# A change to a kernel

A Trainium2 kernel in raw Bass. Each change is traced through the code before it is run; then its result is given, and at the end why.

## The reference

~~~python
import numpy as np
import jax
import jax.numpy as jnp
def _softmax(x, axis=-1):
    return jax.nn.softmax(x, axis=axis)
def _gelu(x):
    return jax.nn.gelu(x, approximate=True)
def _silu(x):
    return jax.nn.silu(x)
def _sigmoid(x):
    return jax.nn.sigmoid(x)
def _layernorm(x, axis=-1, eps=1e-05):
    m = jnp.mean(x, axis=axis, keepdims=True)
    v = jnp.var(x, axis=axis, keepdims=True)
    return (x - m) / jnp.sqrt(v + eps)
def _scatter_add(tgt, idx, src, axis=0):
    return tgt.at[idx].add(src)
def _segment_sum(src, seg, n):
    return jax.ops.segment_sum(src, seg, n)
kernel_name = 'mk_adj_resnorm_d1_adj_r2_20b569'
def setup_inputs(seed: int=0):
    np.random.seed(seed)
    _w = jnp.asarray
    def _rec_inputs():
        import jax
        import jax.numpy as jnp
        _gk = jax.random.key(seed)
        x = 0.0002141 + 1 * jax.random.normal(jax.random.fold_in(_gk, 1), (8192, 128), jnp.float32)
        _a = jax.random.bernoulli(jax.random.fold_in(_gk, 2), 0.000976562, (8192, 8192))
        _a = jnp.logical_or(_a, jnp.swapaxes(_a, -1, -2))
        _a = jnp.logical_or(_a, jnp.eye(8192, dtype=bool))
        adj = _a.astype(jnp.int32)
        return (x, adj)
    x, adj = _rec_inputs()
    def _L0_gnn_setup():
        import jax, jax.numpy as jnp
        import numpy as np
        N, IN_DIM, OUT_DIM, K = (3072, 128, 32, 4)
        NEG_SLOPE = 0.2
        key = jax.random.key(seed)
        k1, k2, k3, k4 = jax.random.split(key, 4)
        h = jax.random.normal(k1, (N, IN_DIM), dtype=jnp.float32)
        adj = jax.random.randint(k2, (N, N), 0, 2, dtype=jnp.int32)
        W = jax.random.normal(k3, (OUT_DIM * K, IN_DIM), dtype=jnp.float32) * (1.414 / np.sqrt(IN_DIM))
        a = jax.random.normal(k4, (K, 2 * OUT_DIM), dtype=jnp.float32) * (1.414 / np.sqrt(OUT_DIM))
        return {'h': h, 'adj': adj, 'W': W, 'a': a}
    _L0_gnn_all = _L0_gnn_setup()
    _L0_gnn_in = {k: v for k, v in _L0_gnn_all.items() if k in ('W', 'a')}
    del _L0_gnn_all
    return {'x': x, 'adj': adj, 'L0_gnn_W': _L0_gnn_in['W'], 'L0_gnn_a': _L0_gnn_in['a']}
def reference(x, adj, L0_gnn_W, L0_gnn_a):
    import jax
    import jax.numpy as jnp
    def _L0_gnn_ref(h, adj, W, a):
        import jax, jax.numpy as jnp
        import numpy as np
        N, IN_DIM, OUT_DIM, K = (3072, 128, 32, 4)
        NEG_SLOPE = 0.2
        n = h.shape[0]
        Wh = (h @ W.T).reshape(n, K, OUT_DIM).transpose(1, 0, 2)
        a1 = a[:, :OUT_DIM]
        a2 = a[:, OUT_DIM:]
        score_src = jnp.einsum('knd,kd->kn', Wh, a1)[:, :, None]
        score_dst = jnp.einsum('knd,kd->kn', Wh, a2)[:, None, :]
        e = jax.nn.leaky_relu(score_src + score_dst, NEG_SLOPE)
        e = jnp.where((adj == 0)[None, :, :], -jnp.inf, e)
        alpha = jax.nn.softmax(e, axis=-1)
        alpha = jnp.nan_to_num(alpha, nan=0.0)
        h_prime = jnp.einsum('kij,kjd->kid', alpha, Wh)
        return h_prime.transpose(1, 0, 2).reshape(n, K * OUT_DIM)
    x = _layernorm(x + _L0_gnn_ref(x, adj, L0_gnn_W, L0_gnn_a), axis=-1)
    return x
_drawn_inputs = setup_inputs
def setup_inputs(seed=0):
    import zlib
    import numpy as np
    out = dict(_drawn_inputs(seed))
    spreads = {}
    factors = {}
    for name, (base, spread) in spreads.items():
        noise = np.random.default_rng([zlib.crc32(name.encode()), seed]).standard_normal(out[name].shape)
        drawn = base * np.exp(spread * noise) if base else spread * noise
        out[name] = jnp.asarray(drawn.astype(out[name].dtype))
    for name, factor in factors.items():
        out[name] = (out[name] * factor).astype(out[name].dtype)
    return out
~~~

## The kernel

This version passes the check below. Parts that the changes do not touch are left out, as marked.

~~~python
from contextlib import ExitStack
import concourse.bass as bass
from concourse import mybir
def gat_layernorm(nc, x, adj, W, a, out):
    fp32, bf16, fp16, i32 = mybir.dt.float32, mybir.dt.bfloat16, mybir.dt.float16, mybir.dt.int32
    u8, i8, fp8 = mybir.dt.uint8, mybir.dt.int8, mybir.dt.float8e4
    ALU = mybir.AluOpType
    ACT = mybir.ActivationFunctionType
    AX = mybir.AxisListType
    P = 128
    N, D_IN = x.shape
    HEADS, D_OUT = a.shape[0], a.shape[1] // 2
    D_ALL = HEADS * D_OUT
    SLOPE, EPS = 0.2, 1e-5
# ... lines 15 to 66 stand in the diff
            return ctx.enter_context(nc.sbuf_tensor(name, shape, dt))
        def sem(name):
            return ctx.enter_context(nc.semaphore(name))
# ... lines 70 to 89 stand in the diff
        zeros = sb("zeros", [P, 2], bf16)
# ... lines 91 to 99 stand in the diff
        d_max = sb("d_max", [P, HEADS], fp32)
        wh_part = sb("wh_part", [P, 2 * XT], fp32)
        wh_big = sb("wh_big", [P, 2], fp32)
        sigma = sb("sigma", [P, 2], fp32)
        late = sb("late", [P, max(CHUNKS * CH, NX * ROWS + 2 * P)], fp32)
        xT = late[:, 0:NX * ROWS].rearrange("p (n r) -> p n r", n=NX)
# ... lines 106 to 112 stand in the diff
        rstd = sb("rstd", [P, IB], fp32)
        eps_t = sb("eps_t", [P, 1], fp32)
        shift = sb("shift", [P, IB], fp32)
# ... lines 116 to 132 stand in the diff
        consts_set = sem("consts_set")
        w_loaded = sem("w_loaded")
        a_set = sem("a_set")
        x_loaded = [sem(f"x_loaded{n}") for n in range(XT)]
        xT_psum = sem("xT_psum")
        xT_copied = sem("xT_copied")
        wT_psum = sem("wT_psum")
        proj_set = sem("proj_set")
        wh_psum = sem("wh_psum")
        wh_copied = sem("wh_copied")
# ... lines 143 to 150 stand in the diff
        args_set = sem("args_set")
        d_set = sem("d_set")
        exps_set = sem("exps_set")
        wide_set = sem("wide_set")
        G0_set = sem("G0_set")
        F0_set = sem("F0_set")
# ... lines 157 to 169 stand in the diff
        acc_act = sem("acc_act")
        res_loaded = sem("res_loaded")
        var_set = sem("var_set")
        low_set = sem("low_set")
        top_set = sem("top_set")
# ... lines 175 to 177 left out
        shift_set = sem("shift_set")
# ... lines 179 to 188 stand in the diff
            n = k % PLACES
            return n + (NS if n >= MIDDLE else 0), MIDDLE + k % NS
        def both(k, n):
            a, b = places(n)[0], places(k)[1]
# ... lines 193 to 201 stand in the diff
        def _(sync):
            sync.sem_inc(stored, 16 * LEAD)
            sync.dma_start(w_sb, W[:, :]).then_inc(w_loaded, 16)
            for side in range(2):
                sync.dma_start(a_col[:, side:side + 1], a[:, side * D_OUT:(side + 1) * D_OUT].rearrange("h (c o) -> h c o", o=1)
# ... lines 207 to 261 stand in the diff
            sync.wait_ge(stored, 16 * done(GROUPS))
        @block.gpsimd
        def _(pool):
# ... lines 265 to 270 left out
            nc.gpsimd.memset(identf, 0.0).then_inc(consts_set, 1)
            pool.wait_ge(consts_set, 1)
            nc.gpsimd.affine_select(out=identb[:, :], in_=identb[:, :], compare_op=ALU.not_equal, fill=1.0,
# ... lines 274 to 300 stand in the diff
                elif part == 5:
                    pool.wait_ge(top_set, 4 * g + 3)
                    pool.wait_ge(low_set, 2 * g + 2)
                    nc.gpsimd.tensor_tensor(top, top, low, ALU.add).then_inc(top_set, 1)
                elif part == 6:
                    pool.wait_ge(rden_set, g + 1)
                    nc.gpsimd.tensor_tensor(top[:, :, 0:D_OUT], top[:, :, 0:D_OUT],
                                            per_row(rden[:, :, :], D_OUT), ALU.mult).then_inc(sum_set, 1)
                else:
                    pool.wait_ge(sum_set, 2 * g + 1)
                    pool.wait_ge(res_loaded, 16 * g + 16)
                    rows_y = y[:, :, :].rearrange("p b (h c) -> p (b h) c", h=HEADS)
                    nc.gpsimd.tensor_tensor(rows_y, rows_y, top[:, :, 0:D_OUT], ALU.add).then_inc(sum_set, 1)
# ... lines 314 to 348 stand in the diff
            inverse_deviation(GROUPS - 1)
        @block.scalar
        def _(act):
            act.sem_inc(acc_act, BANKS + LEAD)
# ... lines 353 to 355 left out
            def copy_x(t):
# ... lines 357 to 359 left out
                nc.scalar.copy(xT[:, t % NX], tr[t % 2][:, :]).then_inc(xT_copied, 1)
            for t in range(XT):
# ... lines 362 to 368 stand in the diff
            nc.scalar.activation(Bv[:, :, :], Bv[:, :, :], ACT.Exp).then_inc(exps_set, 1)
            for n in range(2):
                act.wait_ge(sT_psum, n + 1)
                nc.scalar.copy(s_rows[:, n], tr[n][:, 0:P]).then_inc(s_copied, 1)
# ... lines 373 to 375 left out
            def second_part(m):
# ... lines 377 to 390 stand in the diff
                blk = unit(m)
                n = blk.stop - blk.start
                nc.scalar.copy(G[:, blk, :, 0, :], wide_G[m % NU][:, 0:n]).then_inc(G0_set, 1)
                nc.scalar.copy(F[:, blk, :, 0, :], wide_F[m % NU][:, 0:n]).then_inc(F0_set, 1)
                if m > 0:
                    second_part(m - 1)
            second_part(UNITS - 1)
# ... lines 398 to 406 stand in the diff
                    last = nc.scalar.activation(y[:, b], y[:, b], ACT.Identity, scale=rstd[:, b:b + 1],
                                                bias=shift[:, b:b + 1])
# ... lines 409 to 435 stand in the diff
            take_sums(GROUPS - 1)
            normalise(GROUPS - 1)
        @block.vector
        def _(dve):
# ... lines 440 to 447 left out
            for h in range(HEADS):
                rows = slice(h * D_OUT, (h + 1) * D_OUT)
                last = nc.vector.tensor_copy(a_blk[rows, :].rearrange("p (s h) -> p s h", s=2)[:, :, h], a_col[rows, :])
            last.then_inc(a_set, 1)
# ... lines 452 to 458 stand in the diff
                                            ALU.max, apply_absolute_value=True)
                    last = nc.vector.tensor_copy(sd[:, :, t * IB + 2 * half:t * IB + 2 * half + 2, :],
                                                 src[:, :, D_ALL:PC].rearrange("p b (s h) -> p s b h", s=2))
                last.then_inc(wh_copied, 1)
            dve.wait_ge(wh_copied, XT)
# ... lines 464 to 469 left out
            nc.vector.tensor_tensor(Bv[:, :, :], d_c, D_b, ALU.subtract).then_inc(args_set, 1)
            dve.wait_ge(dve_chain, link(nc.vector.tensor_tensor(alpha[:, :, :], s_c, D_b, ALU.add)))
# ... lines 472 to 485 left out
            def weigh(m):
                blk = unit(m)
                n = blk.stop - blk.start
                for v, to, freed in ((Bv, wide_G, G0_set), (Fv, wide_F, F0_set)):
# ... lines 490 to 492 left out
                    last = nc.vector.tensor_tensor(to[m % NU][:, 0:n], Wh[:, blk],
                                                   v[:, blk, :].unsqueeze(3).to_broadcast([P, n, HEADS, HC]), ALU.mult)
                last.then_inc(wide_set, 1)
            def leave(m):
# ... lines 497 to 499 left out
                if m >= NU:
                    dve.wait_ge(G1_set, m - NU + 1)
# ... lines 502 to 506 left out
            for m in range(UNITS):
# ... lines 508 to 510 left out
                if m == 1:
                    dve.wait_ge(sT_psum, 2)
                    dve.wait_ge(dve_chain, link(nc.vector.tensor_scalar(d_steep, d_neg, STEEP, None, ALU.mult)))
                    nc.vector.tensor_scalar(d_neg, d_neg, -1.0, None, ALU.mult).then_inc(d_set, 1)
                if m == 2:
                    dve.wait_ge(exps_set, 3)
# ... lines 517 to 556 stand in the diff
                def then(ins):
                    got[0] += 1
# ... lines 559 to 565 stand in the diff
                wait_last()
                nc.vector.reciprocal(rden[:, :, :], rden[:, :, :]).then_inc(rden_set, 1)
                for _ in range(3):
                    yield
                dve.wait_ge(sum_set, 2 * g + 2)
                for b in range(IB):
                    last = nc.vector.bn_stats(stats[:, b], y[:, b])
# ... lines 573 to 575 left out
                for b in range(IB):
                    last = nc.vector.bn_aggr(mv[:, b], stats[:, b])
                last.then_inc(dve_chain, 1)
                got[0] += 1
                wait_last()
                nc.vector.tensor_scalar(mv[:, :, 1], mv[:, :, 1], EPS, None, ALU.add).then_inc(var_set, 1)
                assert got[0] == CHAIN_STEP
                for _ in range(1):
                    yield
# ... lines 585 to 602 stand in the diff
                pass
        @block.tensor
        def _(pe):
            pe.wait_ge(consts_set, 3)
            def transpose_x(t):
# ... lines 608 to 610 left out
                for b in range(IB):
                    last = nc.tensor.transpose(tr[t % 2][:, b * P:(b + 1) * P], x_sb[:, t, b], identf)
                last.then_inc(xT_psum, 1)
            def project(t):
                pe.wait_ge(xT_copied, t + 1)
# ... lines 616 to 630 stand in the diff
                if t + 2 < XT:
                    transpose_x(t + 2)
            pe.wait_ge(wh_copied, XT)
            pe.wait_ge(xT_copied, XT)
# ... lines 635 to 659 stand in the diff
                pe.wait_ge(acc_act, done(g * BANKS + k + 1))
                nc.tensor.matmul(acc[k][:, USED:USED + 2], identb[:, :], zeros[:, :], start=True, stop=False,
                                 skip_group_check=True)
# ... lines 663 to 687 stand in the diff
            for g in range(GROUPS):
                group(g)
_INS = ["x", "adj", "L0_gnn_W", "L0_gnn_a"]
# ... lines 691 to 705 left out
~~~

## The check

Each version is built for the chip and then run in the instruction-level simulator with its race detector on. The run must end, and the outputs must be finite and agree with the reference within bounds. A version can fail by a data race, a semaphore race, a deadlock, NaN or inf, wrong values, a read of memory that it has not written, or a refusal by the build. The simulator fills memory that was never written with NaN and refuses most reads of bytes that still belong to an earlier tile.

## Change 1, to the kernel above

~~~diff
--- before.py
+++ after.py
@@ -15,52 +15,53 @@
     STEEP = 2.0 ** 40
     EXPONENT_BITS = 0x7F800000
     TINY = 1e-37
-    ONES = 0x01010101
     U, E = 2, 2
     IB = U * E
     ROWS = IB * P
     GROUPS = N // ROWS
-    QUADS = N // ROWS
     JB = N // P
+    PAIRS = JB // E
     XT = N // ROWS
-    NA = 2
-    N8 = 2
-    NS = 3
-    KEPT = 2
-    PLACES = QUADS + NS
+    CP = 8
+    NC = 2
+    CHUNK = CP * E * P
+    RINGS = HEADS // 2
+    NS = 5
+    PLACES = PAIRS + NS
     MIDDLE = PLACES // 2
     NL = 2
-    WORDS = ROWS * IB // 4
+    NT = 3
+    AHEAD = 2
+    WORDS = ROWS * E // 4
     HC = D_OUT + 1
     BP, FP = 2, 2
     LOW = 2.0 ** 11
     BC, FC = BP * HC, FP * HC
     CH = BC + FC
     CHUNKS = IB * HEADS
-    PER_BANK = 512 // CH
-    BANKS = -(-CHUNKS // PER_BANK)
-    USED = PER_BANK * CH
+    SUMS_OF = 2 * CHUNKS
+    PER_BANK = 512 // BC
+    BANKS = -(-SUMS_OF // PER_BANK)
+    USED = PER_BANK * BC
+    assert BC == FC
     PC = D_ALL + 2 * HEADS
     TJ = 512 // (HEADS * HC)
     UNITS = -(-JB // TJ)
-    NU = BANKS // 2
+    NU = 3
     NX = 4
-    TILES = [(0, 3), (1, 3), (0, 2), (1, 2), (2, 2), (3, 2), (2, 3), (3, 3)]
-    SHARES = ((2, 4, 2),)
-    def tiles(g, q):
-        first_or_last = {0: (1, 5, 2), GROUPS - 1: (3, 4, 1)}
-        n_act, n_pool, n_dve = first_or_last[g] if g in first_or_last else SHARES[q % len(SHARES)]
-        own = TILES[len(TILES) - n_dve:]
-        left = [t for t in TILES if t not in own]
-        act = [t for t in left if t[1] == 3][:n_act]
-        return act, [t for t in left if t not in act], own
-    FIRST = [(q, n) for q in range(QUADS) for n in range(IB)]
+    def tiles(t):
+        n_act = 3 if t % 8 == 5 else 2
+        every = [(e, r) for r in range(RINGS) for e in range(E)]
+        return every[:n_act], every[n_act:]
     EARLY = 4
-    early_pool = {m: FIRST[n] for n, m in enumerate(range(EARLY, UNITS))}
-    rest_first = FIRST[len(early_pool):]
-    early_act = {m: rest_first[n] for n, m in enumerate(range(EARLY, UNITS, 2))}
-    rest_first = rest_first[len(early_act):]
-    PER_QUAD = -(-len(rest_first) // (QUADS - 1))
+    FIRST = [(t, e, r) for t in range(PAIRS) for e in range(E) for r in range(RINGS)]
+    early_pool = FIRST[:30]
+    early_act = {m: FIRST[30 + n] for n, m in enumerate(range(EARLY, UNITS, 2))}
+    rest_first = FIRST[len(early_pool) + len(early_act):]
+    PER_PAIR = -(-len(rest_first) // (PAIRS - 1))
+    def first_tiles(t):
+        own = rest_first[t * PER_PAIR:(t + 1) * PER_PAIR]
+        return own[0::2], own[1::2]
     ctx = ExitStack()
     with ctx:
         def sb(name, shape, dt):
@@ -70,20 +71,15 @@
         G_words = sb("G", [P, JB, HEADS * BC], fp16)
         G = G_words[:, :, :].rearrange("p j (h s c) -> p j h s c", h=HEADS, s=BP)
         F = sb("F", [P, JB, HEADS, FP, HC], fp16)
-        s_two = sb("s_two", [P, KEPT, 2, ROWS], fp32)
-        s_own = sb("s_own", [P, 2, HEADS - KEPT, ROWS], fp32)
-        adj_t = sb("adj_t", [P, NA, IB, ROWS], i32)
-        edge = sb("edge", [P, N8, IB, ROWS], i8)
-        kept = sb("kept", [P, PLACES + NS, WORDS], i32)
-        step = sb("step", [P, NS, HEADS - KEPT, WORDS], i32)
-        rest = sb("rest", [P, NL, HEADS, WORDS], i32)
+        s_two = sb("s_two", [P, 2, RINGS, 2, ROWS], fp32)
+        edge = sb("edge", [P, NC, IB, CHUNK], i8)
+        kept = sb("kept", [P, RINGS, PLACES + NS, WORDS], i32)
+        rest = sb("rest", [P, NL, RINGS, 2, WORDS], i32)
         y = sb("y", [P, IB, D_IN], fp32)
         edge16 = edge[:, :, :, :].bitcast(bf16)
-        step_u8, step_f8, rest_f8 = (
-            t[:, :, :, :].bitcast(dt).rearrange("p n h (u i e) -> p n h u i e", u=U, e=E)
-            for t, dt in ((step, u8), (step, fp8), (rest, fp8)))
-        kept_u8, kept_f8 = (kept[:, :, :].bitcast(dt).rearrange("p n (u i e) -> p n u i e", u=U, e=E) for dt in (u8, fp8))
-        S_words = step[:, :, :, :].rearrange("p n h w -> p (n h w)").bitcast(fp32)
+        kept_u8, kept_f8 = (kept[:, :, :, :].bitcast(dt).rearrange("p r n (i e) -> p r n i e", e=E) for dt in (u8, fp8))
+        rest_f8 = rest[:, :, :, :, :].bitcast(fp8).rearrange("p n r s (i e) -> p n r s i e", e=E)
+        S_words = rest[:, :, :, :, :].rearrange("p n r s w -> p (n r s w)").bitcast(fp32)
         w_sb, identf, proj = S_words[:, 0:D_IN], S_words[:, D_IN:D_IN + P], S_words[:, D_IN + P:D_IN + P + PC]
         a_blk = sb("a_blk", [P, 2 * HEADS], fp32)
         identb = sb("identb", [P, P], bf16)
@@ -91,9 +87,8 @@
         a_col = sb("a_col", [P, 2], fp32)
         sd = sb("sd", [P, 2, JB, HEADS], fp32)
         d_steep, d_neg = sd[:, 0], sd[:, 1]
-        x_sb = kept[:, 0:XT, :].bitcast(fp32).rearrange("p t (b f) -> p t b f", b=IB)
-        s_first = y[:, :, :].rearrange("p b f -> p (b f)")
-        Bv, Fv = (s_own[:, 1, h, 0:JB * HEADS].rearrange("p (j h) -> p j h", h=HEADS) for h in range(2))
+        x_sb = kept[:, :, :, :].rearrange("p r n w -> p (r n w)")[:, 0:XT * IB * D_IN].bitcast(fp32).rearrange("p (t b f) -> p t b f", t=XT, b=IB)
+        Bv, Fv = (s_two[:, 1, r, 0, 0:JB * HEADS].rearrange("p (j h) -> p j h", h=HEADS) for r in range(2))
         alpha = sb("alpha", [P, JB, HEADS], fp32)
         beta = sb("beta", [P, JB, HEADS], fp32)
         d_part = sb("d_part", [P, HEADS], fp32)
@@ -106,7 +101,9 @@
         zs = late[:, 0:JB * HEADS].rearrange("p (j h) -> p j h", h=HEADS)
         left = late[:, JB * HEADS:JB * HEADS + NU * TJ * HEADS * HC].rearrange("p (n j h c) -> p n j h c", n=NU, h=HEADS, c=HC)
         s_rows = late[:, NX * ROWS:NX * ROWS + 2 * P].rearrange("p (n r) -> p n r", n=2)
-        acc_sb = late[:, 0:CHUNKS * CH].rearrange("p (k c) -> p k c", c=CH)
+        FIRST_AT = JB * HEADS + NU * TJ * HEADS * HC
+        s_first = (y[:, :, :].rearrange("p b f -> p (b f)"), late[:, FIRST_AT:FIRST_AT + ROWS])
+        sums_G, sums_F = (late[:, n * CHUNKS * BC:(n + 1) * CHUNKS * BC].rearrange("p (k c) -> p k c", c=BC) for n in range(2))
         rden = sb("rden", [P, IB, HEADS], fp32)
         stats = sb("stats", [P, IB, 6], fp32)
         mv = sb("mv", [P, IB, 2], fp32)
@@ -116,17 +113,16 @@
         half_t = sb("half_t", [P, IB], fp32)
         Wh = G_words[:, :, :].bitcast(fp32)[:, :, 0:HEADS * HC].rearrange("p j (h c) -> p j h c", h=HEADS)
         bank = [ctx.enter_context(nc.psum_tensor(f"bank{n}", [P, 512], fp32)) for n in range(8)]
-        acc, tr = bank[0:BANKS], bank[BANKS:8]
-        wide_G, wide_F = ([acc[2 * n + k][:, 0:TJ * HEADS * HC].rearrange("p (j h c) -> p j h c", h=HEADS, c=HC)
+        acc, pre, tr = bank[0:BANKS], bank[0:2 * NU], bank[2 * NU:8]
+        edge_bank = [bank[6], bank[7], bank[5]]
+        wide_G, wide_F = ([pre[2 * n + k][:, 0:TJ * HEADS * HC].rearrange("p (j h c) -> p j h c", h=HEADS, c=HC)
                            for n in range(NU)] for k in range(2))
-        edgeT16 = [t[:, :].bitcast(bf16).rearrange("p (u i) -> p u i", u=U) for t in tr]
-        edgeT8 = [t[:, :].bitcast(i8).rearrange("p (u i e) -> p u i e", u=U, e=E) for t in tr]
-        edgeT = [t[:, :].bitcast(i32).unsqueeze(1).to_broadcast([P, 2, WORDS]) for t in tr]
+        edgeT16 = [t[:, 0:WORDS].bitcast(bf16) for t in edge_bank]
+        edgeT = [t[:, 0:WORDS].bitcast(i32).unsqueeze(1).unsqueeze(1).to_broadcast([P, RINGS, 2, WORDS]) for t in edge_bank]
         sT = nc.dram_tensor("sT_scratch", [HEADS, N], fp32, kind="Internal").ap()
         x_v = x.rearrange("(t u p e) f -> t p u e f", u=U, p=P, e=E)
         o_v = out.rearrange("(t u p e) f -> t p u e f", u=U, p=P, e=E)
-        adj_v = adj.rearrange("(g u p e) (q n) -> g q p u e n", u=U, p=P, e=E, n=ROWS)
-        sT_v = sT.rearrange("h (t n) -> t h n", n=ROWS)
+        adj_v = adj.rearrange("(g u p e) (c n) -> g c p u e n", u=U, p=P, e=E, n=CHUNK)
         sT_rows = sT.rearrange("h (n j p) -> n j h p", n=2, p=P)
         def blocks(t):
             return t.rearrange("p (u e) f -> p u e f", u=U)
@@ -143,8 +139,7 @@
         sT_psum = sem("sT_psum")
         s_copied = sem("s_copied")
         s_stored = sem("s_stored")
-        own_loaded = [sem(f"own_loaded{n}") for n in range(2)]
-        two_loaded = [sem(f"two_loaded{n}") for n in range(KEPT)]
+        two_loaded = [sem(f"two_loaded{n}") for n in range(2)]
         first_loaded = sem("first_loaded")
         d_part_set = sem("d_part_set")
         d_max_set = sem("d_max_set")
@@ -157,13 +152,12 @@
         left_set = sem("left_set")
         G1_set = sem("G1_set")
         f_set = sem("f_set")
-        adj_loaded = [sem(f"adj_loaded{n}") for n in range(NA)]
-        edge_set = sem("edge_set")
+        edge_loaded = [sem(f"edge_loaded{n}") for n in range(NC)]
         transposed = sem("transposed")
         act_compared = sem("act_compared")
         pool_compared = sem("pool_compared")
-        dve_compared = sem("dve_compared")
         step_set = sem("step_set")
+        step_done = sem("step_done")
         rest_set = sem("rest_set")
         rest_done = sem("rest_done")
         acc_done = sem("acc_done")
@@ -179,10 +173,12 @@
         y_set = sem("y_set")
         stored = sem("stored")
         dve_chain = sem("dve_chain")
-        def chunks_of(b):
-            return min(PER_BANK, CHUNKS - b * PER_BANK)
-        def quad_no(g, q):
-            return g * QUADS + q
+        def place_of(n):
+            return n // PER_BANK, n % PER_BANK * BC
+        def sums_in(b):
+            return min(PER_BANK, SUMS_OF - b * PER_BANK)
+        def pair_no(g, t):
+            return g * PAIRS + t
         def unit(m):
             return slice(m * TJ, min(m * TJ + TJ, JB))
         def places(k):
@@ -193,9 +189,9 @@
             return slice(min(a, b), max(a, b) + 1, abs(b - a)), a < b
         block = ctx.enter_context(nc.Block())
         LEAD = 4
-        CLOSING = (2, 3, 4, 5, 6, 7, 9, 10)
-        S_QUADS = (6, 8, 10, 12)
-        SCALED = 15
+        CLOSING = (4, 6, 8, 10, 12, 14, 18, 20)
+        SUMS, FINISH, DEVIATION, SCALED = 2, 16, 26, 30
+        STORE, RESIDUAL, S_PAIRS = 8, 14, (12, 16)
         def done(n):
             return n + LEAD
         @block.sync
@@ -207,55 +203,42 @@
                                ).then_inc(w_loaded, 16)
             for t in range(XT):
                 sync.dma_start(blocks(x_sb[:, t]), x_v[t]).then_inc(x_loaded[t], 16)
-            def load_s(g, h, to, loaded):
-                sync.dma_start(to, sT_v[g, h].unsqueeze(0).to_broadcast([P, ROWS])).then_inc(loaded, 16)
-            def load_own(g, h):
-                load_s(g, h, s_own[:, g % 2, h - KEPT], own_loaded[g % 2])
-            def load_two(g, later):
-                if g + later < GROUPS:
-                    load_s(g + later, g % 2, s_two[:, g % 2, 1 - later], two_loaded[g % 2])
-            def load_adj(g, q):
-                k = quad_no(g, q)
-                if k >= NA:
-                    sync.wait_ge(edge_set, k - NA + 1)
-                for u in range(U):
-                    sync.dma_start(adj_t[:, q % NA, u * E:(u + 1) * E], adj_v[g, q, :, u]).then_inc(adj_loaded[q % NA], 16)
+            def load_first(r):
+                sync.dma_start(s_first[r], sT[2 * r + 1, 0:ROWS].unsqueeze(0).to_broadcast([P, ROWS])).then_inc(first_loaded, 16)
+            def load_two(g, r):
+                n = min(2, GROUPS - g)
+                to = s_two[:, g % 2, r, 0:n].rearrange("p g i -> p (g i)")
+                sync.dma_start(to, sT[2 * r + g % 2, g * ROWS:(g + n) * ROWS].unsqueeze(0).to_broadcast([P, n * ROWS])
+                               ).then_inc(two_loaded[g % 2], 16)
             def store_rows(g):
                 sync.wait_ge(y_set, done(g + 1))
                 sync.dma_start(o_v[g], blocks(y)).then_inc(stored, 16)
             def load_rows(g):
                 if g == 0:
-                    sync.wait_ge(rest_done, QUADS)
+                    sync.wait_ge(rest_done, PAIRS)
                 else:
                     sync.wait_ge(stored, 16 * done(g))
                 sync.dma_start(blocks(y), x_v[g]).then_inc(res_loaded, 16)
+            for n in range(2):
+                sync.wait_ge(s_copied, n + 1)
+                sync.dma_start(sT_rows[n], s_rows[:, n]).then_inc(s_stored, 16)
+            sync.wait_ge(s_stored, 32)
+            for r in range(RINGS):
+                load_first(r)
+            for r in range(RINGS):
+                load_two(0, r)
             for g in range(GROUPS):
-                for q in range(QUADS):
-                    load_adj(g, q)
-                    if g == 0 and q + 1 == NA:
-                        for n in range(2):
-                            sync.wait_ge(s_copied, n + 1)
-                            sync.dma_start(sT_rows[n], s_rows[:, n]).then_inc(s_stored, 16)
-                        sync.wait_ge(s_stored, 32)
-                        load_s(0, 1, s_first, first_loaded)
-                        load_two(0, 0)
-                        load_two(0, 1)
-                        load_own(0, 2)
-                        load_own(0, 3)
-                    if q == 4 and g > 1:
+                for t in range(PAIRS):
+                    if t == STORE and g > 1:
                         store_rows(g - 2)
-                    if q == 7 and g > 0:
+                    if t == RESIDUAL and g > 0:
                         load_rows(g - 1)
-                    if q in S_QUADS and g + 1 < GROUPS:
+                    if t in S_PAIRS and g + 1 < GROUPS:
                         if g == 0:
                             sync.wait_ge(wide_set, UNITS)
-                        else:
-                            sync.wait_ge(rest_done, quad_no(g, 0))
-                        n = S_QUADS.index(q)
-                        if n < 2:
-                            load_two(g + 1, n)
-                        else:
-                            load_own(g + 1, n)
+                            sync.wait_ge(G1_set, UNITS)
+                        sync.wait_ge(rest_done, pair_no(g, 0) + 1)
+                        load_two(g + 1, S_PAIRS.index(t))
             store_rows(GROUPS - 2)
             load_rows(GROUPS - 1)
             store_rows(GROUPS - 1)
@@ -274,27 +257,32 @@
                                     base=0, pattern=[[-1, P]], channel_multiplier=1).then_inc(consts_set, 1)
             nc.gpsimd.affine_select(out=identf, in_=identf, compare_op=ALU.not_equal, fill=1.0,
                                     base=0, pattern=[[-1, P]], channel_multiplier=1).then_inc(consts_set, 1)
-            def take_edges(k):
-                pool.wait_ge(adj_loaded[k % NA], 16 * U * (k // NA + 1))
-                if k >= N8:
-                    pool.wait_ge(transposed, k - N8 + 1)
-                nc.gpsimd.tensor_scalar(edge[:, k % N8], adj_t[:, k % NA], 1.0, -1.0, ALU.min, ALU.max).then_inc(edge_set, 1)
+            def load_edges(c):
+                if c >= NC:
+                    pool.wait_ge(transposed, (c - NC + 1) * CP)
+                for u in range(U):
+                    nc.gpsimd.dma_start(edge[:, c % NC, u * E:(u + 1) * E], adj_v[c // (PAIRS // CP), c % (PAIRS // CP), :, u]
+                                        ).then_inc(edge_loaded[c % NC], 16)
+            def compare(out, scores, j, h):
+                return nc.gpsimd.tensor_scalar(out, scores, STEEP, d_steep[:, j, h:h + 1], ALU.mult, ALU.add)
+            def compare_first(t, e, r):
+                return compare(kept_u8[:, r, places(t)[0], :, e], s_first[r], t * E + e, 2 * r + 1)
             def close(g, part):
-                top, low = acc_sb[:, :, 0:HC], acc_sb[:, :, BC:BC + HC]
+                top, low = sums_G[:, :, 0:HC], sums_F[:, :, 0:HC]
                 def per_row(v, width):
                     return v.rearrange("p b h -> p (b h)").unsqueeze(2).to_broadcast([P, CHUNKS, width])
                 rows = slice(g * IB, (g + 1) * IB)
                 if part == 0:
                     pool.wait_ge(acc_act, done((g + 2) * BANKS))
-                    nc.gpsimd.tensor_tensor(low, low, acc_sb[:, :, BC + HC:CH], ALU.add).then_inc(low_set, 1)
+                    nc.gpsimd.tensor_tensor(low, low, sums_F[:, :, HC:FC], ALU.add).then_inc(low_set, 1)
                 elif part == 1:
-                    nc.gpsimd.tensor_scalar(acc_sb[:, :, HC:BC], acc_sb[:, :, HC:BC], 1.0 / LOW, None, ALU.mult).then_inc(top_set, 1)
+                    nc.gpsimd.tensor_scalar(sums_G[:, :, HC:BC], sums_G[:, :, HC:BC], 1.0 / LOW, None, ALU.mult).then_inc(top_set, 1)
                 elif part == 2:
                     pool.wait_ge(low_set, 2 * g + 1)
                     nc.gpsimd.tensor_tensor(low, low, per_row(beta[:, rows, :], HC), ALU.mult).then_inc(low_set, 1)
                 elif part == 3:
                     pool.wait_ge(top_set, 4 * g + 1)
-                    nc.gpsimd.tensor_tensor(top, top, acc_sb[:, :, HC:BC], ALU.add).then_inc(top_set, 1)
+                    nc.gpsimd.tensor_tensor(top, top, sums_G[:, :, HC:BC], ALU.add).then_inc(top_set, 1)
                 elif part == 4:
                     pool.wait_ge(top_set, 4 * g + 2)
                     nc.gpsimd.tensor_tensor(top, top, per_row(alpha[:, rows, :], HC), ALU.mult).then_inc(top_set, 1)
@@ -314,35 +302,39 @@
             def inverse_deviation(g):
                 pool.wait_ge(var_set, done(g + 1))
                 nc.gpsimd.tensor_tensor(rstd[:, :], mv[:, :, 1], half_t[:, :], ALU.pow).then_inc(rstd_set, 1)
-            for k in range(N8):
-                take_edges(k)
+            for c in range(NC):
+                load_edges(c)
             pool.wait_ge(d_part_set, 1)
             nc.gpsimd.partition_all_reduce(d_max[:, :], d_part[:, :], P, bass.bass_isa.ReduceOp.max).then_inc(d_max_set, 1)
             pool.wait_ge(d_part_set, 2)
             nc.gpsimd.partition_all_reduce(wh_big[:, 1:2], wh_big[:, 0:1], P, bass.bass_isa.ReduceOp.max).then_inc(d_max_set, 1)
-            for m in range(UNITS):
-                if m == EARLY:
-                    pool.wait_ge(d_set, 1)
-                    pool.wait_ge(first_loaded, 16)
-                if m in early_pool:
-                    q, n = early_pool[m]
-                    nc.gpsimd.tensor_scalar(kept_u8[:, places(q)[0], n // E, :, n % E], s_first, STEEP,
-                                            d_steep[:, q * IB + n, 1:2], ALU.mult, ALU.add)
+            pool.wait_ge(d_set, 1)
+            pool.wait_ge(first_loaded, 32)
+            for tile in early_pool:
+                compare_first(*tile)
             for g in range(GROUPS):
-                pool.wait_ge(own_loaded[g % 2], 32 * (g // 2 + 1))
-                for q in range(QUADS):
-                    k = quad_no(g, q)
+                h = g % 2
+                pool.wait_ge(two_loaded[h], 32 * (g // 2 + 1))
+                for t in range(PAIRS):
+                    k = pair_no(g, t)
                     if k >= NS:
-                        pool.wait_ge(rest_done, k - NS + 1)
-                    for n, h in tiles(g, q)[1]:
-                        last = nc.gpsimd.tensor_scalar(step_u8[:, k % NS, h - KEPT, n // E, :, n % E], s_own[:, g % 2, h - KEPT],
-                                                       STEEP, d_steep[:, q * IB + n, h:h + 1], ALU.mult, ALU.add)
+                        pool.wait_ge(step_done, k - NS + 1)
+                        pool.wait_ge(rest_set, k - NS + 1)
+                    if g == 0:
+                        for tile in first_tiles(t)[1]:
+                            compare_first(*tile)
+                    for e, r in tiles(t)[1]:
+                        if g + 1 < GROUPS:
+                            two, in_order = both(k, k + PAIRS)
+                            last = compare(kept_u8[:, r, two, :, e], s_two[:, h, r, ::-1] if in_order else s_two[:, h, r], t * E + e, 2 * r + h)
+                        else:
+                            last = compare(kept_u8[:, r, places(k)[1], :, e], s_two[:, h, r, 0], t * E + e, 2 * r + h)
                     last.then_inc(pool_compared, 1)
-                    if k + N8 < GROUPS * QUADS:
-                        take_edges(k + N8)
-                    if q in CLOSING and g > 0:
-                        close(g - 1, CLOSING.index(q))
-                    if q == 13 and g > 0:
+                    if t % CP == 0 and NC <= k // CP + 1 < GROUPS * PAIRS // CP:
+                        load_edges(k // CP + 1)
+                    if t in CLOSING and g > 0:
+                        close(g - 1, CLOSING.index(t))
+                    if t == DEVIATION and g > 0:
                         inverse_deviation(g - 1)
             for part in range(len(CLOSING)):
                 close(GROUPS - 1, part)
@@ -362,7 +354,7 @@
                 copy_x(t)
                 if t == 1:
                     act.wait_ge(wT_psum, 1)
-                    nc.scalar.copy(proj, acc[BANKS - 1][:, 0:PC]).then_inc(proj_set, 1)
+                    nc.scalar.copy(proj, pre[2 * NU - 1][:, 0:PC]).then_inc(proj_set, 1)
             act.wait_ge(args_set, 1)
             nc.scalar.activation(Fv[:, :, :], Bv[:, :, :], ACT.Exp, scale=SLOPE).then_inc(exps_set, 1)
             act.wait_ge(exps_set, 1)
@@ -377,14 +369,14 @@
                 act.wait_ge(left_set, m + 1)
                 blk = unit(m)
                 nc.scalar.activation(G[:, blk, :, 1, :], left[:, m % NU, 0:blk.stop - blk.start], ACT.Copy, scale=LOW).then_inc(G1_set, 1)
-            def compare(out, scores, q, b, h):
-                return nc.scalar.activation(out, scores, ACT.Sigmoid, scale=STEEP, bias=d_steep[:, q * IB + b, h:h + 1])
-            def compare_first(q, b):
-                compare(kept_u8[:, places(q)[0], b // E, :, b % E], s_first, q, b, 1)
+            def compare(out, scores, j, h):
+                return nc.scalar.activation(out, scores, ACT.Sigmoid, scale=STEEP, bias=d_steep[:, j, h:h + 1])
+            def compare_first(t, e, r):
+                return compare(kept_u8[:, r, places(t)[0], :, e], s_first[r], t * E + e, 2 * r + 1)
             for m in range(UNITS):
                 if m == EARLY:
                     act.wait_ge(d_set, 1)
-                    act.wait_ge(first_loaded, 16)
+                    act.wait_ge(first_loaded, 32)
                 if m in early_act:
                     compare_first(*early_act[m])
                 act.wait_ge(wide_set, m + 1)
@@ -398,9 +390,9 @@
             def take_sums(g):
                 act.wait_ge(var_set, done(g))
                 for b in range(BANKS):
-                    n_ch = chunks_of(b)
+                    n = sums_in(b) * BC
                     act.wait_ge(acc_done, g * BANKS + b + 1)
-                    nc.scalar.copy(late[:, b * USED:b * USED + n_ch * CH], acc[b][:, 0:n_ch * CH]).then_inc(acc_act, 1)
+                    nc.scalar.copy(late[:, b * USED:b * USED + n], acc[b][:, 0:n]).then_inc(acc_act, 1)
             def normalise(g):
                 act.wait_ge(shift_set, g + 1)
                 for b in range(IB):
@@ -409,27 +401,25 @@
                 last.then_inc(y_set, 1)
             def group(g):
                 h = g % 2
-                act.wait_ge(two_loaded[h], 32 * (g // 2 + 1) if g + 1 < GROUPS else 32 * (g // 2) + 16)
-                act.wait_ge(own_loaded[g % 2], 32 * (g // 2 + 1))
-                for q in range(QUADS):
-                    k = quad_no(g, q)
+                act.wait_ge(two_loaded[h], 32 * (g // 2 + 1))
+                for t in range(PAIRS):
+                    k = pair_no(g, t)
                     if k >= NS:
-                        act.wait_ge(rest_done, k - NS + 1)
-                    for b in range(IB):
+                        act.wait_ge(step_done, k - NS + 1)
+                        act.wait_ge(rest_set, k - NS + 1)
+                    if g == 0:
+                        for tile in first_tiles(t)[0]:
+                            compare_first(*tile)
+                    for e, r in tiles(t)[0]:
                         if g + 1 < GROUPS:
-                            two, in_order = both(k, k + QUADS)
-                            compare(kept_u8[:, two, b // E, :, b % E], s_two[:, h] if in_order else s_two[:, h, ::-1], q, b, h)
+                            two, in_order = both(k, k + PAIRS)
+                            last = compare(kept_u8[:, r, two, :, e], s_two[:, h, r, ::-1] if in_order else s_two[:, h, r], t * E + e, 2 * r + h)
                         else:
-                            compare(kept_u8[:, places(k)[1], b // E, :, b % E], s_two[:, h, 1], q, b, h)
-                    if g == 0:
-                        for n, b in rest_first[q * PER_QUAD:(q + 1) * PER_QUAD]:
-                            compare_first(n, b)
-                    for b, n in tiles(g, q)[0]:
-                        last = compare(step_u8[:, k % NS, n - KEPT, b // E, :, b % E], s_own[:, g % 2, n - KEPT], q, b, n)
+                            last = compare(kept_u8[:, r, places(k)[1], :, e], s_two[:, h, r, 0], t * E + e, 2 * r + h)
                     last.then_inc(act_compared, 1)
-                    if q == 1 and g > 0:
+                    if t == SUMS and g > 0:
                         take_sums(g - 1)
-                    if q == SCALED and g > 0:
+                    if t == SCALED and g > 0:
                         normalise(g - 1)
             for g in range(GROUPS):
                 group(g)
@@ -452,7 +442,7 @@
             for t in range(XT):
                 dve.wait_ge(wh_psum, t + 1)
                 for half in range(2):
-                    src = acc[2 * (t % NU) + half][:, 0:2 * PC].rearrange("p (b c) -> p b c", b=2)
+                    src = pre[2 * (t % NU) + half][:, 0:2 * PC].rearrange("p (b c) -> p b c", b=2)
                     nc.vector.tensor_copy(Wh[:, t * IB + 2 * half:t * IB + 2 * half + 2, :, 0:D_OUT],
                                           src[:, :, 0:D_ALL].rearrange("p b (h c) -> p b h c", h=HEADS))
                     nc.vector.tensor_reduce(wh_part[:, 2 * t + half:2 * t + half + 1], src[:, :, 0:D_ALL], AX.XY,
@@ -517,40 +507,18 @@
                     nc.vector.tensor_scalar(alpha[:, :, :], alpha[:, :, :], sigma[:, 1:2], None, ALU.mult)
                     nc.vector.tensor_scalar(beta[:, :, :], beta[:, :, :], sigma[:, 1:2], None, ALU.mult)
             leave(UNITS - 1)
-            def compare(g, q):
-                k = quad_no(g, q)
-                if q == 0:
-                    dve.wait_ge(own_loaded[g % 2], 32 * (g // 2 + 1))
+            def take_step(k):
                 dve.wait_ge(transposed, k + 1)
-                for b, h in tiles(g, q)[2]:
-                    last = nc.vector.scalar_tensor_tensor(step_u8[:, k % NS, h - KEPT, b // E, :, b % E], s_own[:, g % 2, h - KEPT],
-                                                          d_neg[:, q * IB + b, h:h + 1], edgeT8[q % 2][:, b // E, :, b % E],
-                                                          ALU.is_ge, ALU.logical_and)
-                last.then_inc(dve_compared, 1)
-            def take_step(g, q):
-                k = quad_no(g, q)
-                dve.wait_ge(dve_compared, k + 1)
                 dve.wait_ge(act_compared, k + 1)
                 dve.wait_ge(pool_compared, k + 1)
-                if len(tiles(g, q)[2]) == E:
-                    nc.vector.scalar_tensor_tensor(step[:, k % NS, 1, 0:WORDS // U], edgeT[q % 2][:, 1, 0:WORDS // U], ONES,
-                                                   step[:, k % NS, 1, 0:WORDS // U], ALU.bitwise_and, ALU.bitwise_and)
-                    nc.vector.scalar_tensor_tensor(step[:, k % NS, 0], edgeT[q % 2][:, 0], ONES,
-                                                   step[:, k % NS, 0], ALU.bitwise_and, ALU.bitwise_and)
-                else:
-                    nc.vector.scalar_tensor_tensor(step[:, k % NS], edgeT[q % 2], ONES,
-                                                   step[:, k % NS], ALU.bitwise_and, ALU.bitwise_and)
-                nc.vector.scalar_tensor_tensor(kept[:, both(k, k)[0]], edgeT[q % 2], ONES, kept[:, both(k, k)[0]],
-                                               ALU.bitwise_and, ALU.bitwise_and).then_inc(step_set, 1)
-            def take_rest(g, q):
-                k = quad_no(g, q)
+                nc.vector.tensor_tensor(kept[:, :, both(k, k)[0]], edgeT[k % NT], kept[:, :, both(k, k)[0]], ALU.bitwise_and
+                                        ).then_inc(step_set, 1)
+            def take_rest(k):
                 dve.wait_ge(step_set, k + 1)
                 if k >= NL:
                     dve.wait_ge(rest_done, k - NL + 1)
-                nc.vector.scalar_tensor_tensor(rest[:, k % NL, KEPT:HEADS], step[:, k % NS], ONES, edgeT[q % 2],
-                                               ALU.bitwise_xor, ALU.bitwise_and)
-                nc.vector.scalar_tensor_tensor(rest[:, k % NL, 0:KEPT], kept[:, both(k, k)[0]], ONES, edgeT[q % 2],
-                                               ALU.bitwise_xor, ALU.bitwise_and).then_inc(rest_set, 1)
+                nc.vector.tensor_tensor(rest[:, k % NL], kept[:, :, both(k, k)[0]], edgeT[k % NT], ALU.bitwise_xor
+                                        ).then_inc(rest_set, 1)
             CHAIN0, CHAIN_STEP = links[0], 3
             def finish(g):
                 got = [0]
@@ -559,7 +527,7 @@
                     ins.then_inc(dve_chain, 1)
                 def wait_last():
                     dve.wait_ge(dve_chain, CHAIN0 + g * CHAIN_STEP + got[0])
-                top = acc_sb[:, :, 0:HC]
+                top = sums_G[:, :, 0:HC]
                 dve.wait_ge(top_set, 4 * g + 4)
                 then(nc.vector.tensor_scalar(rden[:, :, :], top[:, :, D_OUT].rearrange("p (b h) -> p b h", h=HEADS),
                                              TINY, None, ALU.max))
@@ -585,18 +553,15 @@
                 dve.wait_ge(rstd_set, g + 1)
                 nc.vector.scalar_tensor_tensor(shift[:, :], mv[:, :, 0], -1.0, rstd[:, :], ALU.mult, ALU.mult
                                                ).then_inc(shift_set, 1)
-            compare(0, 0)
             for g in range(GROUPS):
                 closing = iter(()) if g == 0 else finish(g - 1)
-                for q in range(QUADS):
-                    take_step(g, q)
-                    if q + 1 < QUADS:
-                        compare(g, q + 1)
-                    elif g + 1 < GROUPS:
-                        compare(g + 1, 0)
-                    take_rest(g, q)
-                    if q >= 8:
+                for t in range(PAIRS):
+                    take_step(pair_no(g, t))
+                    if t > 0:
+                        take_rest(pair_no(g, t - 1))
+                    if t >= FINISH and t % 2 == 0:
                         next(closing, None)
+                take_rest(pair_no(g, PAIRS - 1))
                 for _ in closing:
                     pass
             for _ in finish(GROUPS - 1):
@@ -616,15 +581,15 @@
                 if t >= NU:
                     pe.wait_ge(wh_copied, t - NU + 1)
                 for b in range(IB):
-                    last = nc.tensor.matmul(acc[2 * (t % NU) + b // 2][:, (b % 2) * PC:(b % 2 + 1) * PC],
+                    last = nc.tensor.matmul(pre[2 * (t % NU) + b // 2][:, (b % 2) * PC:(b % 2 + 1) * PC],
                                             xT[:, t % NX, b * P:(b + 1) * P], proj, start=True, stop=True)
                 last.then_inc(wh_psum, 1)
             transpose_x(0)
             transpose_x(1)
             pe.wait_ge(a_set, 1)
             pe.wait_ge(w_loaded, 48)
-            nc.tensor.transpose(acc[BANKS - 1][:, 0:P], w_sb, identf)
-            nc.tensor.matmul(acc[BANKS - 1][:, P:PC], w_sb, a_blk[:, :], start=True, stop=True).then_inc(wT_psum, 1)
+            nc.tensor.transpose(pre[2 * NU - 1][:, 0:P], w_sb, identf)
+            nc.tensor.matmul(pre[2 * NU - 1][:, P:PC], w_sb, a_blk[:, :], start=True, stop=True).then_inc(wT_psum, 1)
             pe.wait_ge(proj_set, 1)
             for t in range(XT):
                 project(t)
@@ -635,25 +600,28 @@
             for n in range(2):
                 nc.tensor.transpose(tr[n][:, 0:P], sd[:, 0, n * JB // 2:(n + 1) * JB // 2, :].rearrange("p j h -> p (j h)"), identf
                                     ).then_inc(sT_psum, 1)
-            def transpose_edges(q):
-                for u in range(U):
-                    for b in range(IB):
-                        last = nc.tensor.transpose(edgeT16[q % 2][:, u, b * P:(b + 1) * P],
-                                                   edge16[:, q % N8, b, u * P:(u + 1) * P], identb[:, :])
+            def transpose_edges(k):
+                c = k // CP
+                if k % CP == 0:
+                    pe.wait_ge(edge_loaded[c % NC], 16 * U * (c // NC + 1))
+                if k >= NT:
+                    pe.wait_ge(rest_set, k - NT + 1)
+                for b in range(IB):
+                    last = nc.tensor.transpose(edgeT16[k % NT][:, b * P:(b + 1) * P],
+                                               edge16[:, c % NC, b, k % CP * P:(k % CP + 1) * P], identb[:, :])
                 last.then_inc(transposed, 1)
-            def add_quad(q, matrices, values, width, first, before=None, after=None):
-                for k in range(BANKS):
-                    if before is not None:
+            def add_pair(t, matrices, values, first, before=None, after=None):
+                for c in range(CHUNKS):
+                    b, h = c // HEADS, c % HEADS
+                    k, col = place_of(first + c)
+                    if before is not None and (first + c) % PER_BANK == 0:
                         before(k)
-                    for c in range(k * PER_BANK, k * PER_BANK + chunks_of(k)):
-                        b, h = c // HEADS, c % HEADS
-                        col = c % PER_BANK * CH + first
-                        for n in range(IB):
-                            last = nc.tensor.matmul(acc[k][:, col:col + width],
-                                                    matrices[h][:, n // E, b * P:(b + 1) * P, n % E],
-                                                    values[:, q * IB + n, h].rearrange("p s c -> p (s c)"),
-                                                    start=False, stop=False, skip_group_check=True)
-                    if after is not None:
+                    for e in range(E):
+                        last = nc.tensor.matmul(acc[k][:, col:col + BC],
+                                                matrices[h][:, b * P:(b + 1) * P, e],
+                                                values[:, t * E + e, h].rearrange("p s c -> p (s c)"),
+                                                start=False, stop=False, skip_group_check=True)
+                    if after is not None and (first + c + 1 == SUMS_OF or (first + c + 1) % PER_BANK == 0):
                         after(k)
                 return last
             def open_bank(g, k):
@@ -663,25 +631,35 @@
             def close_bank(k):
                 nc.tensor.matmul(acc[k][:, USED:USED + 2], identb[:, :], zeros[:, :], start=False, stop=True,
                                  skip_group_check=True).then_inc(acc_done, 1)
+            def by_head(g, k):
+                older, newer = places(k)
+                kept_first = both(k, k)[1]
+                two = [(newer, int(kept_first)), (older, int(not kept_first))]
+                two = two if g % 2 == 0 else two[::-1]
+                return [(r, place, side) for r in range(RINGS) for place, side in two]
+            def add_step(g, t):
+                k = pair_no(g, t)
+                pe.wait_ge(step_set, k + 1)
+                add_pair(t, [kept_f8[:, r, place] for r, place, _ in by_head(g, k)], G, 0,
+                         (lambda b: open_bank(g, b)) if t == 0 else None, close_bank if t + 1 == PAIRS else None).then_inc(step_done, 1)
+            def add_rest(g, t):
+                k = pair_no(g, t)
+                add_pair(t, [rest_f8[:, k % NL, r, side] for r, _, side in by_head(g, k)], F, CHUNKS,
+                         (lambda b: open_bank(g, b)) if t == 0 else None, close_bank if t + 1 == PAIRS else None).then_inc(rest_done, 1)
             def group(g):
-                for q in range(QUADS):
-                    k = quad_no(g, q)
-                    pe.wait_ge(step_set, k + 1)
-                    older, newer = places(k)
-                    kept_first = both(k, k)[1]
-                    two = [(newer, int(kept_first)), (older, int(not kept_first))]
-                    two = two if g % 2 == 0 else two[::-1]
-                    add_quad(q, [kept_f8[:, n] for n, _ in two] + [step_f8[:, k % NS, h] for h in range(HEADS - KEPT)],
-                             G, BC, 0, before=(lambda b: open_bank(g, b)) if q == 0 else None)
-                    pe.wait_ge(rest_set, k + 1)
-                    if k + 2 < GROUPS * QUADS:
-                        pe.wait_ge(edge_set, k + 3)
-                        transpose_edges(q + 2)
-                    add_quad(q, [rest_f8[:, k % NL, n] for n in [n for _, n in two] + list(range(KEPT, HEADS))], F, FC, BC, after=close_bank if q + 1 == QUADS else None
-                             ).then_inc(rest_done, 1)
+                for t in range(PAIRS):
+                    k = pair_no(g, t)
+                    add_step(g, t)
+                    if t > 0:
+                        pe.wait_ge(rest_set, k)
+                    if k + AHEAD < GROUPS * PAIRS:
+                        transpose_edges(k + AHEAD)
+                    if t > 0:
+                        add_rest(g, t - 1)
+                pe.wait_ge(rest_set, pair_no(g, PAIRS - 1) + 1)
+                add_rest(g, PAIRS - 1)
             pe.wait_ge(s_copied, 2)
-            for k in range(2):
-                pe.wait_ge(edge_set, k + 1)
+            for k in range(AHEAD):
                 transpose_edges(k)
             pe.wait_ge(G1_set, UNITS)
             pe.wait_ge(f_set, UNITS)
~~~

### Trace

1. The hunks in order.
- Constants: CP=8, NC=2, CHUNK=2048, RINGS=2, PAIRS=32, NS=5, PLACES=37, MIDDLE=18, NT=3, AHEAD=2, WORDS=256, PER_BANK=7, BANKS=5, USED=462, NU=3; new tile sharing.
- SBUF: `adj_t`, `s_own`, `step` removed; `s_two`, `edge`, `kept`, `rest` reshaped; `x_sb`, `Bv`, `Fv`, `w_sb`, `identf`, `proj`, `s_first`, sums moved.
- PSUM: `pre`=banks 0-5, `acc`=0-4, `edge_bank`=6,7,5.
- Semaphores: `edge_loaded`, `step_done` new; `own_loaded`, `adj_loaded`, `edge_set`, `dve_compared` gone.
- Sync: new loads and positions. Pool: casting DMAs, compares, `close` views. ACT: compares, `take_sums`. DVE: `take_step`, `take_rest`. PE: `add_step`, `add_rest`, `transpose_edges`.

2. Space, in bytes per partition. `s_two` 16384, `edge` 16384, `kept` 2·42·256·4=86016, `rest` 8192: 126976. `G` and `F` 67584, `sd` 2048, `late` 2304·4=9216, `y` 2048, `alpha` and `beta` 2048: 209920. The small tensors (identb 256, wh_part 128, stats 96, rden 64 and the rest) add about 720, giving 210640, plus a few hundred of padding. The Trainium skill's SBUF page leaves about 208 KiB, 212992 bytes. It fits, narrowly.

3. Overlays. `x_sb` takes 8192 of 21504 words of `kept`; the first compares wait for `d_set`, which follows `sT_psum` 2, after PE's x transposes. `identf` and `proj` lie in `rest`; `take_rest(0)` follows `transposed` 1, behind their uses on PE. `s_first[1]` is late[1444:1956], past `left`, which ends at 1444, and before `s_rows` at 2048; it overlays `xT`, whose matmuls precede `sT_psum`, `s_copied`, `s_stored`, then the load. `Bv` and `Fv` lie in `s_two[:,1]`; `load_two(1, r)` waits for `wide_set` and `G1_set` at UNITS. Nothing is overwritten early.

4. Edge loads. `nc.gpsimd.dma_start(edge[...], adj_v[...])` casts i32 to i8; the Trainium skill's DMA page allows casts from GpSimd only, and this is GpSimd. The shapes are [128,2,2048] on both sides. Values are 0 or 1, so dropping the clamp changes nothing. Chunk 2 is issued at k=8 after `transposed` ≥ 8; PE transposes pair 7 in iteration 5, so Pool gets through. PE needs chunk 2 in iteration 14. Last: k=496 loads 63, and k=504 gives 64, excluded. Each slot has its own semaphore at 32 per fill, and a refill follows the PE wait on the old fill, so no foreign increment meets a wait.

5. Does a compare overwrite a live place? At pair k the places are (k+32)%37 and k%5 in the middle; the earlier user of both is pair k-5. Waits: `step_done` ≥ k-4 (PE has read it) and `rest_set` ≥ k-4 (DVE has read it). For k=5: ≥1, pair 0. Older places are 0-17 and 23-41, newer 18-22, disjoint. In group 0 the places of pairs 32-36 start empty. Closed by those two waits.

6. Is every first tile written before use? FIRST has 128 tiles, 30 early on Pool, 9 on ACT, 89 left, PER_PAIR=3. After trip t, 39+3(t+1) are written against a need of 4t+4: 42≥4, 90≥68 at t=16, 128 at t=31. Both engines' `act_compared`/`pool_compared` increments follow their shares.

7. Order of heads. `s_two` index 0 is group g, index 1 is g+1. If `both(k, k+PAIRS)` has a<b, the lower place belongs to g+1, and `[::-1]` is used; agrees. `by_head` gives newer, older for even g, so heads 0..3 are in order; the rest side is `int(kept_first)` for newer, right. g=15 loads only one row set and compares only index 0.

8. Mask arithmetic. `kept & edge`, then `kept ^ edge`: edge=1 gives the complement, edge=0 gives 0. The lack of ONES is harmless since edge bytes are 0 or 1. Operands have three free dimensions, one input in PSUM, one in SBUF: legal by the PSUM page's limit of one PSUM tensor input.

9. Edge banks. The transpose of k+2 overwrites bank (k-1)%3 and waits for `rest_set` ≥ k, thus for pair k-1's last DVE read. Bank 5 also holds `wide_F[2]`; its first edge use, k=2, follows the `G1_set` and `f_set` waits. `acc` stops at bank 4, so PE accumulation and DVE edge reads do not meet.

10. Accumulators. `add_step` opens banks 0,1,2 at c=0,7,14; `add_rest` opens 3,4 at 21,28. Bank 2 carries sums 14-20, opened once before either kind is written there. Closing: 0,1 in `add_step(31)`, then 2,3,4 in `add_rest(31)`, the order `take_sums` expects. Reopening waits `acc_act` ≥ 5g+k+5; the start value is 9, so group 0 passes and group 1 bank 0 needs 10, the first copy. Widths 462·4+264=2112 fit `late`.

11. Cycles. At group g, t=0, PE waits for `take_sums` at ACT's t=2; ACT needs `step_done` ≥ k-4=30 of the previous 32: supplied. DVE runs `take_rest(31)` before draining `closing`, so `acc_done` arrives. `finish` starts at t=16 (Pool part 5 at 14), needs `sum_set` at t=22 (Pool at 20) and `rstd_set` at t=26, while Pool raises the latter at its own t=26. Can Pool reach 26? It needs `rest_set` ≥ 22 and `step_done` ≥ 22 in the group; DVE has issued 26 rests and 27 steps by then. It can. ACT's normalise at 30 follows shift at 26.

12. Sync runs ahead but `load_two(g+1)` waits `rest_done` ≥ 32g+1, after all compares of group g-1 that read that slot. `load_rows(0)` waits for 32 rests, after the last reads of `s_first[0]` in `y`. Stores and residual loads alternate through `stored`: 64 at first, 80 after store 0, as group 1's load requires.

13. The forecast is a pass. The riskiest access is the compare into reused `kept` places, closed by `act.wait_ge(rest_set, k - NS + 1)` with its `step_done` twin on both engines. The residual doubt is the tight space and lines left out.

Verdict before the run: it passes the check (chance of passing: 80 in 100).

### Result

The version passed the check. It also gave the right result on a Trainium2 chip.

## Why change 1 passed

A near version gave wrong values:

~~~text
output 0 (8192, 128): relative error 1.464e-01 (under 2e-2 is asked for); farthest at (7251, 29): 2.589627504348755 for -0.508716881275177
~~~

From that version to this one:

~~~diff
--- before.py
+++ after.py
@@ -327,5 +327,5 @@
                         if g + 1 < GROUPS:
                             two, in_order = both(k, k + PAIRS)
-                            last = compare(kept_u8[:, r, two, :, e], s_two[:, h, r] if in_order else s_two[:, h, r, ::-1], t * E + e, 2 * r + h)
+                            last = compare(kept_u8[:, r, two, :, e], s_two[:, h, r, ::-1] if in_order else s_two[:, h, r], t * E + e, 2 * r + h)
                         else:
                             last = compare(kept_u8[:, r, places(k)[1], :, e], s_two[:, h, r, 0], t * E + e, 2 * r + h)
@@ -414,5 +414,5 @@
                         if g + 1 < GROUPS:
                             two, in_order = both(k, k + PAIRS)
-                            last = compare(kept_u8[:, r, two, :, e], s_two[:, h, r] if in_order else s_two[:, h, r, ::-1], t * E + e, 2 * r + h)
+                            last = compare(kept_u8[:, r, two, :, e], s_two[:, h, r, ::-1] if in_order else s_two[:, h, r], t * E + e, 2 * r + h)
                         else:
                             last = compare(kept_u8[:, r, places(k)[1], :, e], s_two[:, h, r, 0], t * E + e, 2 * r + h)
@@ -558,7 +558,9 @@
                 for t in range(PAIRS):
                     take_step(pair_no(g, t))
-                    take_rest(pair_no(g, t))
+                    if t > 0:
+                        take_rest(pair_no(g, t - 1))
                     if t >= FINISH and t % 2 == 0:
                         next(closing, None)
+                take_rest(pair_no(g, PAIRS - 1))
                 for _ in closing:
                     pass
@@ -649,8 +651,12 @@
                     k = pair_no(g, t)
                     add_step(g, t)
+                    if t > 0:
+                        pe.wait_ge(rest_set, k)
                     if k + AHEAD < GROUPS * PAIRS:
                         transpose_edges(k + AHEAD)
-                    pe.wait_ge(rest_set, k + 1)
-                    add_rest(g, t)
+                    if t > 0:
+                        add_rest(g, t - 1)
+                pe.wait_ge(rest_set, pair_no(g, PAIRS - 1) + 1)
+                add_rest(g, PAIRS - 1)
             pe.wait_ge(s_copied, 2)
             for k in range(AHEAD):
~~~

The most breakable place is the strided pair write, where one compare fills two places of `kept` for two groups. `both(k, k + PAIRS)` returns a slice from the lower place and `a < b`, with `a` the place for group g+1 and `b` that for group g. The new `load_two` puts group g's scores at index 0 of `s_two` and g+1's at index 1; the old one, with `1 - later`, put g+1's at index 0. So when `in_order` holds, the lower place needs index 1 first: `s_two[:, h, r, ::-1] if in_order else s_two[:, h, r]`.

The near version has the old choice on Pool and ACT, so groups g and g+1 take each other's scores and the masks are wrong though finite. That fits relative error 1.464e-01. Row 7251 lies in group 14. The other two hunks delay `take_rest` and `add_rest` by one pair; each mask and sum keeps its operands, so likely they do not touch the values. Neither edit was run alone.

The rule, that the layout loaded and the order read must agree, comes from the code. Reuse of places is held by `wait_ge(step_done, k - NS + 1)` and `wait_ge(rest_set, k - NS + 1)`. The chip run was right too.

The trace in hindsight. The forecast was right. Step 7 decided it: it derived which group sits at index 0 and why the lower place takes `[::-1]`, exactly what the near version gets wrong. Recounted: 210640 bytes named against 212992; 128 first tiles as 30, 9 and 89; 5 banks with 462·4+264=2112; 26 rests and 27 steps by t=26 against 22. Step 13 put the main risk on reuse of `kept` places, while the near failure lay in step 7's order. Step 9 leans on `f_set`, whose increments are not printed. The build settles the doubt about space.

To carry over. When a load changes which group sits at which index of a buffer, recheck every reader that picks forward or reversed order, by deriving which place each index must reach.
